# A change to a kernel

A Trainium2 kernel in raw Bass. Each change is traced through the code before it is run; then its result is given, and at the end why.

## The inputs

From the reference program:

~~~python
kernel_name = 'mk_sandwich_d1_jaxref_r8_cf1b76'
~~~

The reference program's inputs, by name, type and shape:

~~~text
L0_attn_x: float32 [16, 256, 256]
L0_attn_W_Q: float32 [16, 256, 128]
L0_attn_W_K: float32 [16, 256, 128]
L0_attn_W_V: float32 [16, 256, 128]
L0_attn_W_O: float32 [16, 128, 256]
L0_attn_b_Q: float32 [16, 128]
L0_attn_b_K: float32 [16, 128]
L0_attn_b_V: float32 [16, 128]
L0_attn_b_O: float32 [256]
L0_ffn_gate_W_packed: int32 [2048, 128]
L0_ffn_gate_scales: float32 [2048, 8]
L0_ffn_up_W_packed: int32 [2048, 128]
L0_ffn_up_scales: float32 [2048, 8]
L0_ffn_down_W_packed: int32 [256, 1024]
L0_ffn_down_scales: float32 [256, 64]
~~~

## The kernel

This version passes the check below. Parts that the changes do not touch are left out, as marked.

~~~python
import concourse.bass as bass
from concourse import mybir
from contextlib import ExitStack
F32 = mybir.dt.float32
F32R = mybir.dt.float32r
I32 = mybir.dt.int32
F16 = mybir.dt.float16
ALU = mybir.AluOpType
ACT = mybir.ActivationFunctionType
P = 128
D = 256
KT = D // P
HEADS = 16
E = 128
SEQ = 256
CHUNK = 512
TT = CHUNK // P
TOKENS = 16 * SEQ
NCH = TOKENS // CHUNK
HG = 4
EPS = 1e-5
MASKED = -100000.0 * float(E) ** 0.5
SCALE = float(E) ** -0.5
# ... lines 24 to 29 stand in the diff
    def __init__(self, sem, value=0):
        self.sem, self.value = sem, value
    def add(self, ins, by=1):
# ... lines 33 to 39 stand in the diff
        def sem(name):
            return ctx.enter_context(nc.semaphore(name))
        wq_p = [sb(f"wq_{s}", [P, HEADS, KT, E], F32R) for s in ("hi", "lo")]
# ... lines 43 to 49 stand in the diff
        bias_v = sb("bias_v", [P, HEADS])
        bias_o = sb("bias_o", [P, D])
        mask = sb("mask", [P, SEQ])
        ident = sb("ident", [P, P])
        power = sb("power", [P, TT])
        x_in = sb("x_in", [P, TT, D])
        x_res = sb("x_res", [P, TT, D])
        xn = sb("xn", [P, TT, D])
        xnT = [sb(f"xnT_{s}", [P, KT, CHUNK], F32R) for s in ("hi", "lo")]
# ... lines 59 to 67 stand in the diff
        stats = sb("stats", [P, TT, 6])
        mv = sb("mv", [P, TT, 2])
        var_eps = sb("var_eps", [P, TT])
        rstd = sb("rstd", [P, TT])
        token = sb("token", [P, 2])
        FB, UB = 3, 3
        fbank = [ctx.enter_context(nc.psum_tensor(f"fbank{i}", [P, 512], F32)) for i in range(FB)]
        ubank = [ctx.enter_context(nc.psum_tensor(f"ubank{i}", [P, 512], F32)) for i in range(UB)]
        obank = [ctx.enter_context(nc.psum_tensor(f"obank{i}", [P, 2, D], F32)) for i in range(2)]
# ... lines 77 to 82 stand in the diff
        s_res_used = sem("residual_added")
        s_stored = sem("x1_stored")
# ... lines 85 to 87 left out
        s_xn = sem("xn_ready")
# ... lines 89 to 98 left out
        s_out = sem("out_ready")
        s_out_used = sem("out_evacuated")
# ... lines 101 to 116 stand in the diff
        FULL0 = KT + 2
        def step_plan(j):
            plan = [("q", j + 1), ("k", j + 1)]
            if j == HEADS - 2:
                plan += [("xT", kt) for kt in range(KT)]
            plan += [("pT", j)]
            if j % HG == 0:
# ... lines 124 to 132 left out
        for j, what in order:
            if what[0] in FULLS:
                group = j // HG if what[0] == "v" else 0
                place[what + (group,)] = len(place)
        assert len(place) == FPC
        def full_index(kind, n, group=0):
            return place[(kind, n, group)]
        block = ctx.enter_context(nc.Block())
# ... lines 141 to 175 stand in the diff
                if bias is None:
                    return act.activation(dst, bank, ACT.Copy)
                return act.activation(dst, bank, ACT.Identity, bias=bias)
            def full(n, dst, bank, bias=None):
                act.wait_ge(s_full, n + 1)
# ... lines 181 to 187 stand in the diff
                               scale=-1.0, accum_out=sums[i][b][:, 1:2]).then_inc(s_exp, 1)
            for kt in range(KT):
                full(kt, xnT[0][:, kt, :], fbank[kt % FB][:])
            act.wait_ge(s_bias, 64)
            full(KT, qT[0][0][:], fbank[KT % FB][:], bias_q[:, 0:1])
# ... lines 193 to 201 stand in the diff
                        n = c * FPC + (FULL0 + i)
                        h = m % HEADS
                        if kind == "q":
                            full(n, qT[h % 2][0][:], bank, bias_q[:, h:h + 1])
                        elif kind == "k":
                            full(n, kT[h % 2][0][:], bank, bias_k[:, h:h + 1])
                        elif kind == "v":
                            full(n, v[0][:, m, :], bank)
                        elif kind == "z":
# ... lines 211 to 213 left out
                    elif kind == "pT":
                        for b in range(2):
# ... lines 216 to 224 stand in the diff
                nc.tensor.matmul(out, a[0], b[0], start=start, stop=False, skip_group_check=skip)
                nc.tensor.matmul(out, a[0], b[1], start=False, stop=False, skip_group_check=skip)
                return nc.tensor.matmul(out, a[1], b[0], start=False, stop=stop,
                                        skip_group_check=skip)
# ... lines 229 to 241 left out
            def scores(i, b, bank):
                q, k = qT[i], kT[i]
                o = b * SEQ
                three(bank[:, 0:P], [p[:, o:o + P] for p in q], [p[:, o:o + P] for p in k],
                      True, True)
                three(bank[:, P:384], [p[:, o + P:o + SEQ] for p in q],
                      [p[:, o:o + SEQ] for p in k], True, True).then_inc(s_scores, 1)
            pe.wait_ge(s_const, 3)
            pe.wait_ge(s_xn, 1)
# ... lines 251 to 257 stand in the diff
                    bank_free(n)
                for kt in range(KT):
                    last = three(fbank[n % FB][:], [p[:, 0, kt, :] for p in w],
                                 [p[:, kt, :] for p in xnT], kt == 0, kt == KT - 1)
# ... lines 262 to 265 left out
            with pe.Fori(0, NCH) as c:
                base = c * FPC
                for j, what in order:
                    kind, m = what
                    if kind in FULLS:
                        i = full_index(kind, m, j // HG if kind == "v" else 0)
                        bank = fbank[(FULL0 + i) % FB]
                        n = base + (FULL0 + i)
# ... lines 274 to 280 stand in the diff
                    elif kind == "xT":
                        bank_free(n)
                        if m == 0:
                            pe.wait_ge(s_xn, c + 2)
# ... lines 285 to 291 stand in the diff
                                         [p[:, kt, m * P:(m + 1) * P] for p in xnT],
                                         [p[:, j:j + HG, kt, :] for p in wv_p],
                                         kt == 0, kt == KT - 1)
                        last.then_inc(s_full, 1)
                    elif kind == "scores":
                        pe.wait_ge(s_lo, base + (FULL0 + full_index("k", m) + 1))
                        for b in range(2):
                            u = 2 * m + b
                            if m == HEADS:
                                pe.wait_ge(s_pT_lo, c * UPC + (UPC - 1 + b))
                            elif u >= UB:
                                pe.wait_ge(s_pT_lo, c * UPC + (u - UB + 1))
                            scores(h % 2, b, ubank[(u % UPC) % UB])
                    elif kind == "pT":
# ... lines 306 to 312 stand in the diff
                            nc.tensor.transpose(bank[:, 2 * P:384], pr[:, 2 * P:384],
                                                ident[:]).then_inc(s_pT, 1)
                    elif kind == "z":
                        bank_free(n)
                        if m % HG == 0:
                            pe.wait_ge(s_lo, base + (FULL0 + full_index("v", TT - 1, m // HG) + 1))
                        e0 = (m % HG) * E
                        for b in range(2):
                            pe.wait_ge(s_pT_lo, c * UPC + (2 * m + b + 1))
                            o = b * SEQ
                            three(bank[:, o:o + SEQ], [p[:, 2 * b, e0:e0 + E] for p in v],
                                  [p[:, 0:SEQ] for p in pT[b]], True, False)
                            last = three(bank[:, o + P:o + SEQ],
                                         [p[:, 2 * b + 1, e0:e0 + E] for p in v],
                                         [p[:, SEQ:384] for p in pT[b]], False, True)
                        last.then_inc(s_full, 1)
                    elif kind == "out":
# ... lines 330 to 336 stand in the diff
                                         [p[:, m, :] for p in wo_p],
                                         m == 0 and t % 2 == 0, m == HEADS - 1, skip=True)
                        if m == HEADS - 1:
                            last.then_inc(s_out, 1)
        @block.vector
        def _(dve):
            chain = Tally(s_dve)
            def after(ins, loop=None):
                chain.add(ins)
                dve.wait_ge(s_dve, chain.value if loop is None else loop + chain.value)
            def full(n, dst, hi, bank, bias=None):
                dve.wait_ge(s_hi, n + 1)
                if bias is None:
                    ins = dve.tensor_tensor(dst, bank, hi.bitcast(F32), ALU.subtract)
                else:
                    ins = dve.scalar_tensor_tensor(dst, bank, bias, hi.bitcast(F32),
                                                   ALU.add, ALU.subtract)
                ins.then_inc(s_lo, 1)
            def mask_scores(u, i, b, bank):
                dve.wait_ge(s_scores, u + 1)
# ... lines 357 to 363 stand in the diff
            def normalise(u, i, b, loop):
# ... lines 365 to 371 stand in the diff
                for i in (t, t + 1):
                    last = dve.bn_stats(stats[:, i, :], src[:, i, :])
                after(last, loop)
# ... lines 375 to 384 left out
            def finish_x1(part, c, loop):
# ... lines 386 to 392 left out
                elif part == 4:
                    dve.wait_ge(s_xres, c * 16 + 16)
                    dve.tensor_tensor(xn[:], xn[:], x_res[:], ALU.add).then_inc(s_res_used, 1)
            def norm_next_x(part, c, loop):
                if part in (0, 1):
                    dve.wait_ge(s_x, c * 16 + 32)
                    stats_of(x_in, 2 * part, loop)
                    if part == 1:
                        moments()
                elif part in (2, 3):
                    dve.wait_ge(s_rstd, c * 2 + 3)
                    dve.wait_ge(s_stored, c * 16 + 16)
# ... lines 405 to 410 stand in the diff
                stats_of(x_in, t, None)
            moments()
            dve.wait_ge(s_rstd, 1)
            for t in (0, 2):
                last = standardise(xn, x_in, t)
            last.then_inc(s_xn, 1)
            for kt in range(KT):
                full(kt, xnT[1][:, kt, :], xnT[0][:, kt, :], fbank[kt % FB][:])
            dve.wait_ge(s_bias, 64)
            full(KT, qT[0][1][:], qT[0][0][:], fbank[KT % FB][:], bias_q[:, 0:1])
            full(KT + 1, kT[0][1][:], kT[0][0][:], fbank[(KT + 1) % FB][:], bias_k[:, 0:1])
            dve.wait_ge(s_const, 3)
            for b in range(2):
# ... lines 424 to 430 stand in the diff
                loop = c * per_step
                for j, what in order:
                    kind, m = what
                    h = m % HEADS
                    if kind in FULLS:
                        i = full_index(kind, m, j // HG if kind == "v" else 0)
# ... lines 437 to 442 left out
                        elif kind == "v":
                            full(n, v[1][:, m, :], v[0][:, m, :], bank)
                        elif kind == "z":
                            full(n, zT[1][:], zT[0][:], bank, bias_v[:, h:h + 1])
                            if j < 5:
# ... lines 448 to 453 stand in the diff
                        for b in range(2):
                            u = 2 * m + b
                            dve.wait_ge(s_pT_hi, c * UPC + (u + 1))
                            dve.tensor_tensor(pT[b][1][:], ubank[u % UB][:, 0:384],
                                              pT[b][0][:].bitcast(F32),
                                              ALU.subtract).then_inc(s_pT_lo, 1)
# ... lines 460 to 476 left out
        def _(pool):
# ... lines 478 to 481 left out
            pool.affine_select(out=ident[:], in_=ident[:], compare_op=ALU.not_equal, fill=1.0,
                               base=0, pattern=[[-1, P]], channel_multiplier=1).then_inc(s_const, 1)
# ... lines 484 to 487 left out
            chain = Tally(s_pool, 2)
            def roots(count, loop):
                pool.wait_ge(s_var, count)
                pool.sem_inc(s_pool_held, 1)
                chain.add(pool.tensor_scalar(var_eps[:], mv[:, :, 1], EPS, 1.0, ALU.add, ALU.mult))
# ... lines 493 to 533 stand in the diff
        x_res = sb("x1_res", [P, TT, D])
        xn = sb("x1n", [P, TT, D])
        y = sb("y", [P, TT, D])
        xnT = [sb(f"x1nT_{s}", [P, KT, CHUNK], F32R) for s in ("hi", "lo")]
        sq = [sb(f"sq{i}", [P, CHUNK]) for i in range(2)]
        th = [sb(f"th{i}", [P, CHUNK]) for i in range(2)]
        act_v = [sb(f"inter{i}", [P, CHUNK]) for i in range(2)]
        iT = [[sb(f"iT{i}_{s}", [P, CHUNK], F32R) for s in ("hi", "lo")] for i in range(4)]
# ... lines 542 to 544 left out
        rstd = sb("rstd2", [P, TT])
        token = sb("token2", [P, 2])
# ... lines 547 to 561 stand in the diff
        s_rstd = sem("rstd2_ready")
        s_xn = sem("x1n_ready")
# ... lines 564 to 572 left out
        s_iT_lo = sem("inter_lo")
        s_down = sem("down_ready")
# ... lines 575 to 591 stand in the diff
            if j == NT - 2:
                return [("xT", 0), ("down", j), ("gu", j + 2)]
            return [("gu", j + 2), ("down", j)]
        order = [(j, what) for j in range(NT) for what in plan(j)]
        block = ctx.enter_context(nc.Block())
# ... lines 597 to 610 stand in the diff
                if c is NCH - 1:
                    sp.dma_start(x_in[:], x1_v[:, 0:TT, :]).then_inc(s_x, 16)
                else:
                    sp.dma_start(x_in[:], x1_v[:, bass.ds((c + 1) * TT, TT), :]).then_inc(s_x, 16)
            def finish(c):
                sp.wait_ge(s_y, c + 1)
                sp.dma_start(out_v[:, bass.ds((c - 1) * TT, TT), :], y[:]).then_inc(s_stored, 16)
            def residual(c):
                sp.dma_start(x_res[:], x1_v[:, bass.ds(c * TT, TT), :]).then_inc(s_xres, 16)
            look_ahead(0)
            sp.wait_ge(s_y, 1)
# ... lines 622 to 630 left out
            sp.wait_ge(s_stored, 16 + NCH * 16)
        @block.scalar
        def _(act):
            def x_hi(kt, count):
                act.wait_ge(s_xT, count)
                act.activation(xnT[0][:, kt, :], (gbank, hbank)[kt][2][:],
                               ACT.Copy).then_inc(s_xT_hi, 1)
            def square(n, j):
                act.wait_ge(s_gu, n + 1)
                act.activation(sq[j % 2][:], gbank[slot(j)][:], ACT.Square).then_inc(s_sq, 1)
            def tanh(n, j):
                act.wait_ge(s_arg, n + 1)
                act.activation(th[j % 2][:], th[j % 2][:], ACT.Tanh,
                               scale=GELU_C * GELU_A).then_inc(s_tanh, 1)
# ... lines 645 to 655 stand in the diff
            tanh(0, 0)
            square(1, 1)
            inter_hi(0, 0)
            tanh(1, 1)
            with act.Fori(0, NCH) as c:
                base = c * NT
# ... lines 662 to 669 left out
                act.wait_ge(s_stored, c * 16 + 16)
# ... lines 671 to 675 left out
        def _(pe):
            def three(out, a, b, start, stop, skip=False):
                nc.tensor.matmul(out, a[0], b[0], start=start, stop=False, skip_group_check=skip)
                nc.tensor.matmul(out, a[0], b[1], start=False, stop=False, skip_group_check=skip)
                return nc.tensor.matmul(out, a[1], b[0], start=False, stop=stop,
                                        skip_group_check=skip)
            def transpose_x(count):
                pe.wait_ge(s_xn, count)
                for kt in range(KT):
                    bank = (gbank, hbank)[kt][2]
                    for t in range(TT):
                        last = nc.tensor.transpose(bank[:, t * P:(t + 1) * P],
                                                   xn[:, t, kt:D:KT], ident[:])
# ... lines 689 to 703 stand in the diff
                base = c * NT
                for j, (kind, m) in order:
                    if kind == "xT":
                        pe.wait_ge(s_inter, base + (m + NT - 1))
                        transpose_x(c + 2)
                    elif kind == "gu":
                        if m == NT:
                            pe.wait_ge(s_xT_lo, c * KT + 2 * KT)
                            pe.wait_ge(s_inter, base + NT)
                        elif 3 <= m < NT:
                            pe.wait_ge(s_inter, base + (m - 2))
                        gate_up(m)
                    else:
                        pe.wait_ge(s_iT_hi, base + (m + 1))
                        pe.wait_ge(s_iT_lo, base + (m + 1))
# ... lines 719 to 727 stand in the diff
        @block.vector
        def _(dve):
            chain = Tally(s_dve)
            def after(ins, loop=None):
                chain.add(ins)
                dve.wait_ge(s_dve, chain.value if loop is None else loop + chain.value)
# ... lines 734 to 747 left out
            def finish_y(part, c, loop):
# ... lines 749 to 756 left out
                else:
                    t = 2 * (part - 4)
                    dve.wait_ge(s_xres, c * 16 + 16)
# ... lines 760 to 763 left out
            def norm_next_x(part, c, loop):
                if part in (0, 1):
                    dve.wait_ge(s_x, c * 16 + 32)
# ... lines 767 to 769 left out
                elif part in (2, 3):
                    dve.wait_ge(s_rstd, c * 2 + 3)
                    last = standardise(xn, x_in, 2 * (part - 2))
                    if part == 3:
                        last.then_inc(s_xn, 1)
            def x_lo(kt, count):
                dve.wait_ge(s_xT_hi, count)
                dve.tensor_tensor(xnT[1][:, kt, :], (gbank, hbank)[kt][2][:],
                                  xnT[0][:, kt, :].bitcast(F32), ALU.subtract).then_inc(s_xT_lo, 1)
            def argument(n, j):
                dve.wait_ge(s_sq, n + 1)
                dve.scalar_tensor_tensor(th[j % 2][:], sq[j % 2][:], 1.0 / GELU_A,
                                         gbank[slot(j)][:], ALU.add, ALU.mult).then_inc(s_arg, 1)
            def gated(n, j, loop):
                dve.wait_ge(s_tanh, n + 1)
                after(dve.scalar_tensor_tensor(act_v[j % 2][:], th[j % 2][:], 1.0,
                                               gbank[slot(j)][:], ALU.add, ALU.mult), loop)
# ... lines 787 to 814 stand in the diff
            dve.wait_ge(s_rstd, 1)
            for t in (0, 2):
                last = standardise(xn, x_in, t)
            last.then_inc(s_xn, 1)
            for kt in range(KT):
                x_lo(kt, kt + 1)
# ... lines 821 to 823 left out
            per_step = NT + 6
            start = chain.value
            with dve.Fori(0, NCH) as c:
                base = c * NT
                loop = c * per_step
                for j, (kind, m) in order:
# ... lines 830 to 832 left out
                    elif kind == "gu":
                        if m >= 2:
                            argument(base + m, m)
                            dve.wait_ge(s_iT_lo, base + (m - 1))
# ... lines 837 to 845 left out
        def _(pool):
            pool.memset(power[:], -0.5).then_inc(s_pool, 1)
            pool.memset(ident[:], 0.0).then_inc(s_const, 1)
            pool.memset(token[:, 1:2], 0.0).then_inc(s_stored, 16)
            pool.wait_ge(s_const, 1)
            pool.affine_select(out=ident[:], in_=ident[:], compare_op=ALU.not_equal, fill=1.0,
                               base=0, pattern=[[-1, P]], channel_multiplier=1).then_inc(s_const, 1)
            chain = Tally(s_pool, 1)
            def roots(count, loop):
                pool.wait_ge(s_var, count)
                pool.sem_inc(s_pool_held, 1)
                chain.add(pool.tensor_scalar(var_eps[:], mv[:, :, 1], EPS, 1.0, ALU.add, ALU.mult))
                pool.wait_ge(s_pool, chain.value if loop is None else loop + chain.value)
                pool.tensor_tensor(rstd[:], var_eps[:], power[:], ALU.pow).then_inc(s_rstd, 1)
            def inter_lo(n, j):
# ... lines 861 to 872 stand in the diff
                base = c * NT
                for j, (kind, m) in order:
                    if kind == "gu":
                        inter_lo(base + (m - 1), m - 1)
                        if j == 1:
                            roots(c * 2 + 2, c * 2)
# ... lines 879 to 919 stand in the diff
~~~

## The check

Each version is built for the chip and then run in the instruction-level simulator with its race detector on. The run must end, and the outputs must be finite and agree with the reference within bounds. A version can fail by a data race, a semaphore race, a deadlock, NaN or inf, wrong values, a read of memory that it has not written, or a refusal by the build. The simulator fills memory that was never written with NaN and refuses most reads of bytes that still belong to an earlier tile.

## Change 1, to the kernel above

~~~diff
--- before.py
+++ after.py
@@ -24,6 +24,8 @@
 MLP = 2048
 NT = MLP // P
 BLK = 32
+PIECES = 3 * NT
+PPS = PIECES // NCH
 GELU_C = 0.7978845608028654
 GELU_A = 0.044715
 class Tally:
@@ -33,7 +35,11 @@
         ins.then_inc(self.sem, by)
         self.value += by
         return self.value
-def attention_phase(nc, x_v, wq, wk, wv, wo, bq, bk, bv, bo, x1_v):
+PAIRS = [pair for h in range(0, HEADS, HG) for pair in (
+    (("q", h), ("k", h)), (("v", h), ("v", h + 1)), (("v", h + 2), ("v", h + 3)),
+    (("q", h + 1), ("k", h + 1)), (("o", h), ("o", h + 1)), (("q", h + 2), ("k", h + 2)),
+    (("q", h + 3), ("k", h + 3)), (("o", h + 2), ("o", h + 3)))]
+def attention_phase(nc, x_v, w_pairs, bq, bk, bv, bo, words_v, scales_v, x1_v, w4_v):
     with ExitStack() as ctx:
         def sb(name, shape, dt=F32):
             return ctx.enter_context(nc.sbuf_tensor(name, shape, dt))
@@ -43,7 +49,7 @@
         wk_p = [sb(f"wk_{s}", [P, HEADS, KT, E], F32R) for s in ("hi", "lo")]
         wv_p = [sb(f"wv_{s}", [P, HEADS, KT, E], F32R) for s in ("hi", "lo")]
         wo_p = [sb(f"wo_{s}", [P, HEADS, D], F32R) for s in ("hi", "lo")]
-        RAW = 3
+        RAW = 2
         raw = sb("w_raw", [P, RAW, 2, D])
         bias_q = sb("bias_q", [P, HEADS])
         bias_k = sb("bias_k", [P, HEADS])
@@ -59,9 +65,14 @@
         qT = [[sb(f"qT{i}_{s}", [P, CHUNK], F32R) for s in ("hi", "lo")] for i in range(2)]
         kT = [[sb(f"kT{i}_{s}", [P, CHUNK], F32R) for s in ("hi", "lo")] for i in range(2)]
         v = [sb(f"v_{s}", [P, TT, HG * E], F32R) for s in ("hi", "lo")]
-        probs = [[sb(f"probs{i}{b}", [P, 384]) for b in range(2)] for i in range(2)]
+        probs = [sb(f"probs{b}", [P, 384]) for b in range(2)]
         pT = [[sb(f"pT{b}_{s}", [P, 384], F32R) for s in ("hi", "lo")] for b in range(2)]
         zT = [sb(f"zT_{s}", [P, CHUNK], F32R) for s in ("hi", "lo")]
+        words = sb("words", [P, P], I32)
+        spread = sb("spread", [P, P], I32)
+        scale = sb("scale", [P, P])
+        w4 = sb("w4", [P, 2, P])
+        w4_p = [[sb(f"w4_{i}{s}", [P, 2, P], F32R) for s in ("hi", "lo")] for i in range(2)]
         nmax = [[sb(f"nmax{i}{b}", [P, 2]) for b in range(2)] for i in range(2)]
         sums = [[sb(f"sums{i}{b}", [P, 2]) for b in range(2)] for i in range(2)]
         rsum = [sb(f"rsum{b}", [P, 2]) for b in range(2)]
@@ -77,6 +88,11 @@
         s_w = [sem(f"w_loaded{i}") for i in range(RAW)]
         s_w_split = sem("w_split")
         s_bias = sem("bias_loaded")
+        s_words = sem("words_loaded")
+        s_w4 = sem("w4_dequantised")
+        s_w4_hi = sem("w4_hi")
+        s_w4_lo = sem("w4_lo")
+        s_w4_stored = sem("w4_stored")
         s_const = sem("const_ready")
         s_x = sem("x_loaded")
         s_xres = sem("x_res_loaded")
@@ -101,16 +117,11 @@
         s_dve_held = sem("dve_held")
         s_pool_held = sem("pool_held")
         s_dve = sem("dve_chain")
-        pairs = []
-        for h in range(0, HEADS, HG):
-            pairs += [((wq, wq_p, h), (wk, wk_p, h)), ((wv, wv_p, h), (wv, wv_p, h + 1)),
-                      ((wv, wv_p, h + 2), (wv, wv_p, h + 3)),
-                      ((wq, wq_p, h + 1), (wk, wk_p, h + 1)), ((wo, wo_p, h), (wo, wo_p, h + 1)),
-                      ((wq, wq_p, h + 2), (wk, wk_p, h + 2)),
-                      ((wq, wq_p, h + 3), (wk, wk_p, h + 3)),
-                      ((wo, wo_p, h + 2), (wo, wo_p, h + 3))]
-        def split_count(w, h):
-            return 1 + [any(m[0] is w and m[2] == h for m in pair) for pair in pairs].index(True)
+        parts_of = {"q": wq_p, "k": wk_p, "v": wv_p, "o": wo_p}
+        def split_count(kind, h):
+            return 1 + [(kind, h) in pair for pair in PAIRS].index(True)
+        W4_SLOTS = [5, 6, 7, 11, 12, 13]
+        assert len(W4_SLOTS) == PPS
         FPC = 2 * HEADS + HEADS + (HEADS // HG) * TT + KT
         assert FPC % FB == 0
         UPC = 2 * HEADS
@@ -141,35 +152,15 @@
         @block.sync
         def _(sp):
             sp.dma_start(x_in[:], x_v[:, 0:TT, :]).then_inc(s_x, 16)
-            for n, pair in enumerate(pairs):
+            for n in range(len(PAIRS)):
                 if n >= RAW:
                     sp.wait_ge(s_w_split, n - RAW + 1)
-                for i, (w, _, h) in enumerate(pair):
-                    if w is wo:
-                        dst, src = raw[:, n % RAW, i, :], w[h, :, :]
-                    else:
-                        dst = raw[:, n % RAW, i, :].rearrange("p (k e) -> p k e", k=KT)
-                        src = w[h, :, :].rearrange("(k p) e -> p k e", p=P)
-                    sp.dma_start(dst, src).then_inc(s_w[n % RAW], 16)
+                sp.dma_start(raw[:, n % RAW], w_pairs[n]).then_inc(s_w[n % RAW], 16)
                 if n == RAW - 1:
-                    sp.dma_start(bias_o[:], bo.partition_broadcast(P)).then_inc(s_bias, 16)
                     for dst, src in ((bias_q, bq), (bias_k, bk), (bias_v, bv)):
                         sp.dma_start(dst[:], src[:, :]).then_inc(s_bias, 16)
-            sp.dma_start(x_res[:], x_v[:, 0:TT, :]).then_inc(s_xres, 16)
-            def finish(c):
-                sp.wait_ge(s_res_used, c + 1)
-                sp.dma_start(x1_v[:, bass.ds(c * TT, TT), :], xn[:]).then_inc(s_stored, 16)
-            with sp.Fori(0, NCH - 1) as c:
-                sp.wait_ge(s_xn, c + 1)
-                sp.dma_start(x_in[:], x_v[:, bass.ds((c + 1) * TT, TT), :]).then_inc(s_x, 16)
-                finish(c)
-                sp.dma_start(x_res[:], x_v[:, bass.ds(c * TT, TT), :]).then_inc(s_xres, 16)
-            sp.wait_ge(s_xn, NCH)
-            sp.dma_start(x_in[:], x_v[:, 0:TT, :]).then_inc(s_x, 16)
-            finish(NCH - 1)
-            sp.dma_start(x_res[:], x_v[:, bass.ds((NCH - 1) * TT, TT), :]).then_inc(s_xres, 16)
-            finish(NCH)
-            sp.wait_ge(s_stored, (NCH + 1) * 16)
+                    sp.dma_start(bias_o[:], bo.partition_broadcast(P)).then_inc(s_bias, 16)
+                    sp.dma_start(x_res[:], x_v[:, 0:TT, :]).then_inc(s_xres, 16)
         @block.scalar
         def _(act):
             def split_hi(dst, bank, bias=None):
@@ -181,7 +172,7 @@
                 split_hi(dst, bank, bias).then_inc(s_hi, 1)
             def exps(u, i, b):
                 act.wait_ge(s_masked, u + 1)
-                pr = probs[i][b]
+                pr = probs[b]
                 act.activation(pr[:, 0:P], pr[:, 0:P], ACT.Exp, bias=nmax[i][b][:, 0:1],
                                scale=-1.0, accum_out=sums[i][b][:, 0:1])
                 act.activation(pr[:, P:384], pr[:, P:384], ACT.Exp, bias=nmax[i][b][:, 1:2],
@@ -193,9 +184,33 @@
             full(KT + 1, kT[0][0][:], fbank[(KT + 1) % FB][:], bias_k[:, 0:1])
             for b in range(2):
                 exps(b, 0, b)
+            def finish(c):
+                act.wait_ge(s_res_used, c + 1)
+                act.dma_start(x1_v[:, bass.ds(c * TT, TT), :], xn[:]).then_inc(s_stored, 16)
+            def w4_store(n, k):
+                act.wait_ge(s_w4_lo, n + 2)
+                for part in range(2):
+                    act.dma_start(w4_v[part][:, bass.ds(n, 1)],
+                                  w4_p[k % 2][part][:].unsqueeze(1)).then_inc(s_w4_stored, 16)
+            def w4_hi(n, k):
+                act.wait_ge(s_w4, n + 1)
+                act.wait_ge(s_w4_stored, n * 32 + 32)
+                act.activation(w4_p[k % 2][0][:], w4[:], ACT.Copy).then_inc(s_w4_hi, 1)
+            def w4_load(n):
+                act.dma_start(words[:], words_v[:, bass.ds(n * P, P)]).then_inc(s_words, 16)
+                act.dma_start(scale[:], scales_v[:, bass.ds(n * P, P)].unsqueeze(1).broadcast_to(
+                    [P // 16, 16, P])).then_inc(s_words, 16)
             with act.Fori(0, NCH) as c:
                 for j, what in order:
                     kind, m = what
+                    if kind == "q" and j == 0:
+                        act.wait_ge(s_xn, c + 1)
+                        act.dma_start(x_in[:],
+                                      x_v[:, bass.ds((c + 1) * TT, TT), :]).then_inc(s_x, 16)
+                    if kind == "q" and j == 6:
+                        finish(c)
+                        act.dma_start(x_res[:],
+                                      x_v[:, bass.ds(c * TT, TT), :]).then_inc(s_xres, 16)
                     if kind in FULLS:
                         i = full_index(kind, m, j // HG if kind == "v" else 0)
                         bank = fbank[(FULL0 + i) % FB][:]
@@ -216,9 +231,21 @@
                             u = 2 * m + b
                             act.wait_ge(s_pT, c * UPC + (u + 1))
                             split_hi(pT[b][0][:], ubank[u % UB][:, 0:384]).then_inc(s_pT_hi, 1)
+                        for k, at in enumerate(W4_SLOTS):
+                            if j == at + 2:
+                                w4_store(c * PPS + k, k)
+                        for k, at in enumerate(W4_SLOTS):
+                            if j == at + 1:
+                                w4_hi(c * PPS + k, k)
+                        for k, at in enumerate(W4_SLOTS):
+                            if j == at:
+                                w4_load(c * PPS + k)
                     elif kind == "scores":
                         for b in range(2):
                             exps(c * UPC + (2 * m + b), m % 2, b)
+            finish(NCH)
+            act.wait_ge(s_stored, (NCH + 1) * 16)
+            act.wait_ge(s_w4_stored, (PIECES + 2 - 1) * 32)
         @block.tensor
         def _(pe):
             def three(out, a, b, start, stop, skip=False):
@@ -251,7 +278,7 @@
             for kt in range(KT):
                 transpose_x(kt, kt, fbank[kt % FB])
             pe.wait_ge(s_lo, KT)
-            pe.wait_ge(s_w_split, split_count(wk, 0))
+            pe.wait_ge(s_w_split, split_count("k", 0))
             for m, w in ((0, wq_p), (1, wk_p)):
                 n = KT + m
                 if n >= FB:
@@ -274,7 +301,7 @@
                     h = m % HEADS
                     if kind in ("q", "k"):
                         if kind == "q" and m < HEADS:
-                            pe.wait_ge(s_w_split, split_count(wk, m))
+                            pe.wait_ge(s_w_split, split_count("k", m))
                         if kind == "q" and m == HEADS:
                             pe.wait_ge(s_lo, base + (FULL0 + full_index("xT", KT - 1) + 1))
                         project(n, bank[:], wq_p if kind == "q" else wk_p, h, False)
@@ -285,7 +312,7 @@
                         transpose_x(n, m, bank)
                     elif kind == "v":
                         if m == 0:
-                            pe.wait_ge(s_w_split, split_count(wv, j + HG - 1))
+                            pe.wait_ge(s_w_split, split_count("v", j + HG - 1))
                         bank_free(n)
                         for kt in range(KT):
                             last = three(bank[:].rearrange("p (h e) -> p h e", h=HG),
@@ -306,7 +333,7 @@
                         for b in range(2):
                             u = 2 * m + b
                             bank = ubank[u % UB]
-                            pr = probs[m % 2][b]
+                            pr = probs[b]
                             pe.wait_ge(s_probs, c * UPC + (u + 1))
                             nc.tensor.transpose(bank[:, 0:P], pr[:, 0:P], ident[:])
                             nc.tensor.transpose(bank[:, P:2 * P], pr[:, P:2 * P], ident[:])
@@ -330,7 +357,7 @@
                         pe.wait_ge(s_lo, base + (FULL0 + full_index("z", m) + 1))
                         if m == 0:
                             pe.wait_ge(s_out_used, c + 1)
-                        pe.wait_ge(s_w_split, split_count(wo, m))
+                        pe.wait_ge(s_w_split, split_count("o", m))
                         for t in range(TT):
                             last = three(obank[t // 2][:, t % 2, :],
                                          [p[:, t * P:(t + 1) * P] for p in zT],
@@ -357,7 +384,7 @@
                 dve.sem_inc(s_dve_held, 1)
                 for lo, hi, part in ((0, P, 0), (P, 384, 1)):
                     last = dve.tensor_tensor_reduce(
-                        out=probs[i][b][:, lo:hi], in0=bank[:, lo:hi],
+                        out=probs[b][:, lo:hi], in0=bank[:, lo:hi],
                         in1=mask[:, SEQ - (hi - lo):SEQ], scale=-SCALE, scalar=3.0e38,
                         op0=ALU.add, op1=ALU.min, accum_out=nmax[i][b][:, part:part + 1])
                 last.then_inc(s_masked, 1)
@@ -365,7 +392,7 @@
                 dve.wait_ge(s_exp, u + 1)
                 after(dve.reciprocal(rsum[b][:], sums[i][b][:]), loop)
                 for lo, hi, part in ((0, P, 0), (P, 384, 1)):
-                    last = dve.tensor_scalar_mul(probs[i][b][:, lo:hi], probs[i][b][:, lo:hi],
+                    last = dve.tensor_scalar_mul(probs[b][:, lo:hi], probs[b][:, lo:hi],
                                                  rsum[b][:, part:part + 1])
                 last.then_inc(s_probs, 1)
             def stats_of(src, t, loop):
@@ -405,6 +432,23 @@
                     last = standardise(xn, x_in, 2 * (part - 2))
                     if part == 3:
                         last.then_inc(s_xn, 1)
+            def dequantise(n, loop):
+                dve.wait_ge(s_words, n * 32 + 32)
+                after(dve.tensor_scalar(spread[:], words[:], 0xF0, 12, ALU.bitwise_and,
+                                        ALU.logical_shift_left), loop)
+                after(dve.scalar_tensor_tensor(spread[:], words[:], 0xF, spread[:],
+                                               ALU.bitwise_and, ALU.bitwise_or), loop)
+                dve.tensor_scalar(words[:], spread[:], 0x80008, 12, ALU.bitwise_and,
+                                  ALU.logical_shift_left)
+                after(dve.tensor_scalar(spread[:], spread[:], 0x70007, 9, ALU.bitwise_and,
+                                        ALU.logical_shift_left), loop)
+                after(dve.tensor_tensor(spread[:], spread[:], words[:], ALU.bitwise_or), loop)
+                dve.wait_ge(s_w4_lo, n + 1)
+                pair = spread[:].bitcast(F16).rearrange("p (w r) -> p r w", r=2)
+                for r in range(2):
+                    last = dve.scalar_tensor_tensor(w4[:, r, :], pair[:, r, :], 16384.0,
+                                                    scale[:], ALU.mult, ALU.mult)
+                last.then_inc(s_w4, 1)
             dve.memset(token[:, 0:1], 0.0).then_inc(s_out_used, 1)
             dve.wait_ge(s_x, 16)
             for t in (0, 2):
@@ -424,7 +468,7 @@
                 mask_scores(b, 0, b, ubank[b])
             for b in range(2):
                 normalise(b, 0, b, None)
-            per_step = 2 * HEADS + 6
+            per_step = 2 * HEADS + 6 + 4 * PPS
             start = chain.value
             with dve.Fori(0, NCH) as c:
                 base = c * FPC
@@ -448,6 +492,9 @@
                                 finish_x1(j, c, loop)
                             elif 8 <= j < 12:
                                 norm_next_x(j - 8, c, loop)
+                            for k, at in enumerate(W4_SLOTS):
+                                if j == at:
+                                    dequantise(c * PPS + k, loop)
                         else:
                             full(n, xnT[1][:, m, :], xnT[0][:, m, :], bank)
                     elif kind == "pT":
@@ -493,41 +540,52 @@
                 pool.wait_ge(s_pool, chain.value if loop is None else loop + chain.value)
                 pool.tensor_tensor(rstd[:], var_eps[:], power[:], ALU.pow).then_inc(s_rstd, 1)
             roots(1, None)
-            for n, pair in enumerate(pairs):
-                pool.wait_ge(s_w[n % RAW], 32 * (n // RAW + 1))
+            def w4_lo(n, k):
+                pool.wait_ge(s_w4_hi, n + 1)
+                pool.tensor_tensor(w4_p[k % 2][1][:], w4[:], w4_p[k % 2][0][:].bitcast(F32),
+                                   ALU.subtract).then_inc(s_w4_lo, 1)
+            pool.memset(token[:, 0:1], 0.0).then_inc(s_w4_lo, 1)
+            pool.memset(token[:, 1:2], 0.0).then_inc(s_w4_stored, 32)
+            for n, pair in enumerate(PAIRS):
+                pool.wait_ge(s_w[n % RAW], 16 * (n // RAW + 1))
                 views = []
-                for i, (w, parts, h) in enumerate(pair):
+                for i, (kind, h) in enumerate(pair):
                     src = raw[:, n % RAW, i, :]
-                    if w is not wo:
+                    if kind != "o":
                         src = src.rearrange("p (k e) -> p k e", k=KT)
-                    views.append((src, parts[0][:, h], parts[1][:, h]))
+                    views.append((src, parts_of[kind][0][:, h], parts_of[kind][1][:, h]))
                 for src, hi, lo in views:
                     chain.add(pool.tensor_copy(hi, src))
                 pool.wait_ge(s_pool, chain.value)
                 for src, hi, lo in views:
                     last = pool.tensor_tensor(lo, src, hi.bitcast(F32), ALU.subtract)
                 last.then_inc(s_w_split, 1)
-            with pool.Fori(0, NCH) as c:
-                roots(c * 2 + 2, c * 2)
-                roots(c * 2 + 3, c * 2)
-            roots(NCH * 2 + 2, NCH * 2 - 2)
-def mlp_phase(nc, x1_v, packed, scales, out_v):
+                if n == len(PAIRS) // 4 - 1:
+                    roots(2, None)
+                elif n == len(PAIRS) // 2 - 1:
+                    w4_lo(0, 0)
+                elif n == 3 * len(PAIRS) // 4 - 1:
+                    w4_lo(1, 1)
+                    w4_lo(2, 2)
+                    roots(3, None)
+            for k in range(3, PPS):
+                w4_lo(k, k)
+            base = chain.value - 2
+            with pool.Fori(1, NCH) as c:
+                roots(c * 2 + 2, c * 2 + (base - chain.value))
+                for k in range(3):
+                    w4_lo(c * PPS + k, k)
+                roots(c * 2 + 3, c * 2 + (base - chain.value + 1))
+                for k in range(3, PPS):
+                    w4_lo(c * PPS + k, k)
+            roots(NCH * 2 + 2, None)
+def mlp_phase(nc, x1_v, w4_v, out_v):
     with ExitStack() as ctx:
         def sb(name, shape, dt=F32):
             return ctx.enter_context(nc.sbuf_tensor(name, shape, dt))
         def sem(name):
             return ctx.enter_context(nc.semaphore(name))
-        wg_p = [sb(f"wg_{s}", [P, KT, MLP], F32R) for s in ("hi", "lo")]
-        wu_p = [sb(f"wu_{s}", [P, KT, MLP], F32R) for s in ("hi", "lo")]
-        wd_p = [sb(f"wd_{s}", [P, NT, D], F32R) for s in ("hi", "lo")]
-        WORDS = MLP * D // 2 // P
-        PW = 512
-        words = [sb(f"words{i}", [P, PW], I32) for i in range(3)]
-        scale = [sb(f"scale{i}", [P, PW]) for i in range(3)]
-        spread = sb("spread", [P, PW], I32)
-        signs = sb("signs", [P, PW], I32)
-        codes = sb("codes", [P, PW], I32)
-        wfull = [sb(f"wfull{i}", [P, 2, PW]) for i in range(2)]
+        w4 = [sb(f"w4all_{s}", [P, PIECES, 2, P], F32R) for s in ("hi", "lo")]
         ident = sb("ident2", [P, P])
         power = sb("power2", [P, TT])
         x_in = sb("x1_in", [P, TT, D])
@@ -547,15 +605,12 @@
         gbank = [ctx.enter_context(nc.psum_tensor(f"gbank{i}", [P, 512], F32)) for i in range(3)]
         hbank = [ctx.enter_context(nc.psum_tensor(f"hbank{i}", [P, 512], F32)) for i in range(3)]
         obank = [ctx.enter_context(nc.psum_tensor(f"dbank{i}", [P, 2, D], F32)) for i in range(2)]
-        s_words = [sem(f"words_loaded{i}") for i in range(3)]
+        s_w4 = [sem(f"w4_loaded{q}") for q in range(NT // 2)]
         s_const = sem("const2_ready")
         s_pool = sem("pool2_chain")
         s_dve = sem("dve2_chain")
         s_dve_held = sem("dve2_held")
         s_pool_held = sem("pool2_held")
-        s_wfull = sem("weights_dequantised")
-        s_w_hi = sem("weights_hi")
-        s_w_lo = sem("weights_lo")
         s_x = sem("x1_loaded")
         s_xres = sem("x1_res_loaded")
         s_var = sem("variance2_ready")
@@ -575,17 +630,6 @@
         s_down_used = sem("down_evacuated")
         s_y = sem("y_ready")
         s_stored = sem("out_stored")
-        pieces = [(m, i) for i in range(WORDS // PW) for m in range(3)]
-        def parts(n):
-            m, i = pieces[n]
-            if m < 2:
-                return [[p[:, r, i * PW:(i + 1) * PW] for p in (wg_p, wu_p)[m]]
-                        for r in range(2)]
-            pairs = PW // D
-            return [[p[:, 2 * pairs * i + r:2 * pairs * (i + 1):2, :] for p in wd_p]
-                    for r in range(2)]
-        def like(src, dst):
-            return src if len(dst.shape) == 2 else src.rearrange("p (t h) -> p t h", h=D)
         def slot(j):
             return (j % NT) % 3
         def plan(j):
@@ -597,14 +641,10 @@
         @block.sync
         def _(sp):
             sp.dma_start(x_in[:], x1_v[:, 0:TT, :]).then_inc(s_x, 16)
-            for n, (m, i) in enumerate(pieces):
-                if n >= 3:
-                    sp.wait_ge(s_wfull, n - 2)
-                sp.dma_start(words[n % 3][:],
-                             packed[m][:, i * PW:(i + 1) * PW]).then_inc(s_words[n % 3], 16)
-                sp.dma_start(scale[n % 3][:],
-                             scales[m][:, i * PW:(i + 1) * PW].unsqueeze(1).broadcast_to(
-                                 [P // 16, 16, PW])).then_inc(s_words[n % 3], 16)
+            for q in range(NT // 2):
+                for part in range(2):
+                    sp.dma_start(w4[part][:, q * 6:q * 6 + 6], w4_v[part][:, q * 6:q * 6 + 6]
+                                 ).then_inc(s_w4[q], 16)
             sp.dma_start(x_res[:], x1_v[:, 0:TT, :]).then_inc(s_xres, 16)
             def look_ahead(c):
                 sp.wait_ge(s_xn, c + 1)
@@ -645,11 +685,6 @@
             def inter_hi(n, j):
                 act.wait_ge(s_inter, n + 1)
                 act.activation(iT[j % 4][0][:], act_v[j % 2][:], ACT.Copy).then_inc(s_iT_hi, 1)
-            for n in range(len(pieces)):
-                act.wait_ge(s_wfull, n + 1)
-                for r, dst in enumerate(parts(n)):
-                    last = act.activation(dst[0], like(wfull[n % 2][:, r, :], dst[0]), ACT.Copy)
-                last.then_inc(s_w_hi, 1)
             for kt in range(KT):
                 x_hi(kt, kt + 1)
             square(0, 0)
@@ -689,15 +724,17 @@
                     last.then_inc(s_xT, 1)
             def gate_up(j):
                 i = j % NT
-                for w, banks in ((wg_p, gbank), (wu_p, hbank)):
+                if i % 2 == 0:
+                    pe.wait_ge(s_w4[i // 2], 32)
+                for up, banks in ((0, gbank), (1, hbank)):
                     for kt in range(KT):
-                        last = three(banks[slot(j)][:], [p[:, kt, i * P:(i + 1) * P] for p in w],
+                        n = 6 * (i // 2) + 2 * (i % 2) + up
+                        last = three(banks[slot(j)][:], [p[:, n, kt, :] for p in w4],
                                      [p[:, kt, :] for p in xnT], kt == 0, kt == KT - 1)
                 last.then_inc(s_gu, 1)
             pe.wait_ge(s_const, 2)
             transpose_x(1)
             pe.wait_ge(s_xT_lo, KT)
-            pe.wait_ge(s_w_lo, len(pieces))
             gate_up(0)
             gate_up(1)
             with pe.Fori(0, NCH) as c:
@@ -719,9 +756,10 @@
                         if m == 0:
                             pe.wait_ge(s_down_used, c + 1)
                         for t in range(TT):
-                            last = three(obank[t // 2][:, t % 2, :],
-                                         [p[:, t * P:(t + 1) * P] for p in iT[m % 4]],
-                                         [p[:, m, :] for p in wd_p],
+                            out = obank[t // 2][:, t % 2, :].rearrange("p (h e) -> p h e", e=P)
+                            n = 6 * (m // 2) + 4
+                            last = three(out, [p[:, t * P:(t + 1) * P] for p in iT[m % 4]],
+                                         [p[:, n:n + 2, m % 2, :] for p in w4],
                                          m == 0 and t % 2 == 0, m == NT - 1, skip=True)
                         if m == NT - 1:
                             last.then_inc(s_down, 1)
@@ -787,28 +825,6 @@
                 dve.scalar_tensor_tensor(act_v[j % 2][:], act_v[j % 2][:], 0.5,
                                          hbank[slot(j)][:], ALU.mult, ALU.mult).then_inc(s_inter, 1)
             dve.memset(y[:], 0.0).then_inc(s_down_used, 1)
-            def dequantise(n):
-                w = words[n % 3][:]
-                dve.wait_ge(s_words[n % 3], 32 * (n // 3 + 1))
-                if n >= 2:
-                    dve.wait_ge(s_w_lo, n - 1)
-                after(dve.tensor_scalar(spread[:], w, 0xF0, 12, ALU.bitwise_and,
-                                        ALU.logical_shift_left))
-                after(dve.scalar_tensor_tensor(spread[:], w, 0xF, spread[:], ALU.bitwise_and,
-                                               ALU.bitwise_or))
-                dve.tensor_scalar(signs[:], spread[:], 0x80008, 12, ALU.bitwise_and,
-                                  ALU.logical_shift_left)
-                after(dve.tensor_scalar(codes[:], spread[:], 0x70007, 9, ALU.bitwise_and,
-                                        ALU.logical_shift_left))
-                after(dve.tensor_tensor(codes[:], codes[:], signs[:], ALU.bitwise_or))
-                pair = codes[:].bitcast(F16).rearrange("p (w r) -> p r w", r=2)
-                for r in range(2):
-                    last = dve.scalar_tensor_tensor(wfull[n % 2][:, r, :], pair[:, r, :], 16384.0,
-                                                    scale[n % 3][:], ALU.mult, ALU.mult)
-                last.then_inc(s_wfull, 1)
-            for n in range(len(pieces)):
-                dequantise(n)
-            dve.wait_ge(s_x, 16)
             for t in (0, 2):
                 stats_of(x_in, t, None)
             moments()
@@ -861,12 +877,6 @@
                 pool.wait_ge(s_iT_hi, n + 1)
                 pool.tensor_tensor(iT[j % 4][1][:], act_v[j % 2][:], iT[j % 4][0][:].bitcast(F32),
                                    ALU.subtract).then_inc(s_iT_lo, 1)
-            for n in range(len(pieces)):
-                pool.wait_ge(s_w_hi, n + 1)
-                for r, dst in enumerate(parts(n)):
-                    last = pool.tensor_tensor(dst[1], like(wfull[n % 2][:, r, :], dst[1]),
-                                              dst[0].bitcast(F32), ALU.subtract)
-                last.then_inc(s_w_lo, 1)
             roots(1, None)
             inter_lo(0, 0)
             with pool.Fori(0, NCH) as c:
@@ -879,41 +889,48 @@
                         elif j == 8:
                             roots(c * 2 + 3, c * 2)
             roots(NCH * 2 + 2, NCH * 2 - 2)
-def block_kernel(nc, x, wq, wk, wv, wo, bq, bk, bv, bo, packed, scales, out):
+def block_kernel(nc, x, w_pairs, bq, bk, bv, bo, words, scales, out):
     x_v = x.rearrange("b (t p) d -> p (b t) d", p=P)
     out_v = out.rearrange("b (t p) d -> p (b t) d", p=P)
     x1 = nc.dram_tensor("x1_scratch", (TOKENS + CHUNK, D), F32, kind="Internal").ap()
     x1_v = x1.rearrange("(t p) d -> p t d", p=P)
-    attention_phase(nc, x_v, wq, wk, wv, wo, bq, bk, bv, bo, x1_v)
-    mlp_phase(nc, x1_v[:, TT:, :], packed, scales, out_v)
-_INS = ["L0_attn_x", "L0_attn_W_Q", "L0_attn_W_K", "L0_attn_W_V", "L0_attn_W_O",
-        "L0_attn_b_Q", "L0_attn_b_K", "L0_attn_b_V", "L0_attn_b_O",
-        "L0_ffn_gate_W_packed", "L0_ffn_gate_scales", "L0_ffn_up_W_packed", "L0_ffn_up_scales",
-        "L0_ffn_down_W_packed", "L0_ffn_down_scales"]
+    w4_v = [nc.dram_tensor(f"w4_{s}_scratch", (P, PIECES, 2, P), F32R, kind="Internal").ap()
+            for s in ("hi", "lo")]
+    attention_phase(nc, x_v, w_pairs, bq, bk, bv, bo, words, scales, x1_v, w4_v)
+    mlp_phase(nc, x1_v[:, TT:, :], w4_v, out_v)
 def kernel(**inputs):
     import numpy as _np
     import concourse.bacc as _bacc
     from concourse import mybir as _mybir
     from concourse.bass_utils import run_bass_kernel_spmd as _run
     nc = _bacc.Bacc("TRN2", target_bir_lowering=False, num_devices=1)
-    laid = {name: _np.asarray(inputs[name]) for name in _INS}
-    for name in ("L0_attn_b_Q", "L0_attn_b_K", "L0_attn_b_V"):
-        laid[name] = laid[name].T
-    tiles = _np.arange(MLP).reshape(MLP // (2 * P), P, 2).transpose(0, 2, 1).reshape(MLP)
-    for name in ("L0_ffn_gate_W_packed", "L0_ffn_gate_scales",
-                 "L0_ffn_up_W_packed", "L0_ffn_up_scales"):
-        laid[name] = laid[name][tiles].T
-    for name in ("L0_ffn_down_W_packed", "L0_ffn_down_scales"):
-        w = laid[name]
-        groups = MLP // (2 * P)
-        laid[name] = w.reshape(D, groups, -1).transpose(2, 1, 0).reshape(-1, groups * D)
+    given = {name.removeprefix("L0_"): _np.asarray(a) for name, a in inputs.items()}
+    heads = {kind: given[f"attn_W_{kind.upper()}"] for kind in "qkvo"}
+    for kind in "qkv":
+        heads[kind] = heads[kind].reshape(HEADS, KT, P, E).transpose(0, 2, 1, 3)
+    pairs = _np.stack([_np.stack([heads[kind][h].reshape(P, D) for kind, h in pair], axis=1)
+                       for pair in PAIRS])
+    q = NT // 2
+    def columns(kind):
+        gate, up = (given[f"ffn_{m}_{kind}"].reshape(q, P, 2, -1).transpose(3, 0, 2, 1)
+                    for m in ("gate", "up"))
+        down = given[f"ffn_down_{kind}"].reshape(2, P, q, -1).transpose(3, 2, 0, 1)
+        gate_up = _np.stack([gate, up], axis=3).reshape(gate.shape[0], q, 4, P)
+        return _np.concatenate([gate_up, down], axis=2).reshape(gate.shape[0], PIECES * P)
+    laid = {
+        "x": _np.concatenate([given["attn_x"], given["attn_x"][:CHUNK // SEQ]]),
+        "w_pairs": pairs,
+        "b_Q": given["attn_b_Q"].T, "b_K": given["attn_b_K"].T, "b_V": given["attn_b_V"].T,
+        "b_O": given["attn_b_O"],
+        "words": columns("W_packed"), "scales": columns("scales"),
+    }
     arrays, aps = {}, []
-    for name in _INS:
-        a = _np.ascontiguousarray(laid[name])
+    for name, a in laid.items():
+        a = _np.ascontiguousarray(a)
         arrays[f"in_{name}"] = a
         aps.append(nc.dram_tensor(f"in_{name}", a.shape, _mybir.dt.from_np(a.dtype),
                                   kind="ExternalInput").ap())
     out = nc.dram_tensor("out_0", (16, SEQ, D), _mybir.dt.float32, kind="ExternalOutput").ap()
-    block_kernel(nc, *aps[:9], [aps[9], aps[11], aps[13]], [aps[10], aps[12], aps[14]], out)
+    block_kernel(nc, *aps, out)
     r = _run(nc, [arrays], core_ids=[0])
     return r.results[0]["out_0"]
~~~

### Trace

**1. Hunks.**
- Constants: `PIECES` = 48, `PPS` = 48 // 8 = 6.
- `PAIRS`: 32 pairs, moved to module level.
- SBUF: `RAW` 3 to 2; `probs` loses its first index; new `words`, `spread`, `scale`, `w4`, `w4_p`.
- Semaphores: new `s_words`, `s_w4`, `s_w4_hi`, `s_w4_lo`, `s_w4_stored`.
- Sync: one DMA per pair; the x loads and x1 stores leave it.
- Scalar: takes over those DMAs and adds `w4_load`, `w4_hi`, `w4_store`.
- Tensor: `split_count` by kind; `probs[b]`.
- Vector: `dequantise`; `per_step` grows by `4 * PPS`.
- Pool: `w4_lo`; `roots` calls moved among the splits; loop `Fori(1, NCH)`; last `roots(..., None)`.
- MLP: weights come from `w4_v` through `s_w4[q]`; the scalar, vector and pool weight loops are removed.
- Host layout: `w_pairs`, padded `x`, `words`, `scales`.

**2. SBUF space.** Attention, bytes per partition: weights 131072, raw 4096, biases 1216, mask/ident/power 1552, three x tiles 12288, xnT 8192, qT and kT 16384, v 16384, probs 3072, pT 6144, zT 4096, words/spread/scale 1536, w4 1024, w4_p 4096, small tiles about 250. The sum is about 211400, below about 208 KiB. It fits, apart from padding not shown.

**3. Single `probs`.** Can the mask write of head j+1 hit `probs[b]` while the transposes of head j read it? Scores for u = 2j+3 wait for `s_pT_lo` at u - UB + 1 = 2j+1, which needs unit 2j's transpose. The item `("pT", j)` must therefore precede that scores item on the tensor queue, or the passing kernel would hang. Matmuls complete in program order, so `s_scores` covers the transposes. Closed by `dve.wait_ge(s_scores, u + 1)`.

**4. w4 pipeline counts.** n=0: load at j=5, dequantise at j=5 waits `s_words` 32 and `s_w4_lo` 1 (pool memset). `w4_hi(0)` at j=6 waits `s_w4` 1 and `s_w4_stored` 32 (memset). Store 0 at j=7 waits `s_w4_lo` 2. n=1: hi at j=7 waits stored 64, and store 0 is issued just before it in the same slot. Middle, c=3, k=0, n=18: store 17 went out at j=15 of the previous trip; hi waits 608 = 32 + 18*32. Last: 49*32 = 1568, equal to `(PIECES + 2 - 1) * 32`. Is `words` overwritten early? `w4_hi(n-1)` waits `s_w4` before `w4_load(n)` in scalar order. Counts agree.

**5. Deadlock in the first trip.** Pool stops at n=7 for `roots(2)`: this needs head work through j=1, at most q2/k2 (split 6). At n=15, `w4_lo(0)` needs j=6, so q7/k7 (split 15). At n=23, `w4_lo(2)` needs j=8, q9/k9 (split 20), and `roots(3)` needs j=9, q10/k10 (split 22). Dequantise 2 at j=7 waits for `w4_lo(1)`, which needs only splits 16 to 23 before it. No cycle here.

**6. Vector chain.** `dequantise` makes four `after` calls, matching `4 * PPS`. The write of `spread` behind the unwaited read of it into `words` is a write after a read on the same engine, by an instruction that itself reads `spread` and overwrites it in place. Queue order alone does not settle it, and no wait or explicit drain stands between the two; it is likely accepted here.

**7. Token.** Vector and Pool both memset `token[:, 0:1]`. Pool's comes after `roots(1, None)`, which waits `s_var` 1. Vector produces that after its own memset, in queue order. Ordered.

**8. Pool chain.** `Tally(s_pool, 2)`; `roots(1)` gives 3, 64 split copies give 67, `roots(2)` and `roots(3)` give 69, so `base` = 67. First roots in the loop: offset 2c - 2, chain 70; at c=1 it waits 70, and the actual count after the add is 70. Second: 67 - 70 + 1 = -2, chain 71, waits 71. At c=2 the first waits 72, actual 72. At c=7 the second waits 83, actual 83.

The last is `roots(NCH * 2 + 2, None)`. Chain becomes 72 in Python, and the wait is `s_pool >= 72`. The real count before the add is already 83, so the wait passes before `tensor_scalar(var_eps...)` completes. The following `tensor_tensor(rstd[:], var_eps[:], power[:], ALU.pow)` reads `var_eps` with no completion wait behind its writer. The old call passed 14 and gave 70 + 14 = 84, the true count. The Trainium skill (GPSIMD Engine Reference) says consecutive Pool instructions are no barrier between Q7 cores. Each core here reads its own partitions, so the chip may give the right value, but the ordering by semaphore is gone. A same-engine race is likely to be reported; it is not certain.

**9. MLP vector prologue.** The removed block of `dequantise` ends with `dve.wait_ge(s_x, 16)`. No added line restores it. What remains is `dve.memset(y[:], 0.0)`, then `for t in (0, 2): stats_of(x_in, t, None)`. `x_in` is written by `sp.dma_start(x_in[:], x1_v[:, 0:TT, :]).then_inc(s_x, 16)` in the same block.

Is there another order? `stats_of` as printed runs `bn_stats` and then `after`, which waits on `s_dve` only. The waits that `dequantise` had on `s_words`, `s_w_lo` and the like are also removed. The first vector wait on `s_x` is in `norm_next_x`, at `c * 16 + 32`, inside the loop. The DMA skill page gives about 2 µs of fixed cost before a DMA's data is confirmed. The read of `x_in` is ordered against that DMA by nothing, and comes after one memset only. `standardise(xn, x_in, t)` waits `s_rstd`, which descends from those same statistics and not from the DMA.

**10. Other MLP places.** `s_w4[q]` gets 2*16 and is waited at 32 in `gate_up` for even i; pieces 6q to 6q+5 cover gate, up and down for tiles 2q and 2q+1, and down m reads after `gate_up(m)` in tensor order. `w4_v` in DRAM is covered by the final `act.wait_ge(s_w4_stored, 1568)` before the block ends. Padded `x` has 18 batches, 36 tiles, so `(c+1)*TT` at c=7 ends at 36. In bounds.

**11. Weighing.** The missing `s_x` wait leaves an SBUF read against an unordered DMA write on every schedule. The stale Pool count at the end of attention comes earlier and is the same class, a read of `var_eps` unordered with its write. If values were compared instead, stale `x_in` would spoil chunk 0. The race detector should stop first, on a data race.

Verdict before the run: it fails with a data race (chance of passing: 3 in 100).

### Result

The version was refused by the build.

~~~text
ValueError: only gpsimd can initiate dmas that cast (dtypes that differ, or float32r to float32r), but attempted to cast in_=AP(tensor=SBTensorHandle(name='w4_0hi', shape=VecI64([128, 2, 128]), dtype=dt.float32r, base_partition=0, manual_sbuf_range=None, manual_base_name=None, donated_from=None), offset=0, ap=[[256, 128], [1, 1], [128, 2], [1, 128]], const_val=None, runtime_checks=(), dep_tracking_offset=None) to out=AP(tensor=DRamTensorHandle(name='w4_hi_scratch', shape=VecI64([128, 48, 2, 128]), dtype=dt.float32r, base_partition=0, manual_sbuf_range=None, manual_base_name=None, donated_from=None), offset=RuntimeValue(val=BinaryOp(left=RuntimeValue(val=BinaryOp(left=RuntimeValue(val=RegisterHandles(handles=(RegisterHandle(name="Activation_Activation___fori_137_i_snap_140", engine=Activation),)), min_val=0, max_val=7, guaranteed_mod_val=0, out_of_modulus=1), right=RuntimeValue(val=6, min
  line 899, in block_kernel: attention_phase(nc, x_v, w_pairs, bq, bk, bv, bo, words, scales, x1_v, w4_v)
  line 164, in attention_phase: @block.scalar
  line 236, in _: w4_store(c * PPS + k, k)
  line 193, in w4_store: act.dma_start(w4_v[part][:, bass.ds(n, 1)],
~~~

## Trying a fix

The message, cut inside the destination's offset, refuses a scalar-queue DMA from `w4_0hi` to `w4_hi_scratch`: both are float32r, which counts as a cast, and only gpsimd may cast. Change 1 set this off by declaring `w4_p` and the scratch `F32R` and storing with `act.dma_start`. The MLP load into `w4all_hi` and `w4all_lo` has the same slip on `sp`. The parts are already rounded by their compute writes, so the transfer needs only equal float32 types: an `F32` scratch and `bitcast(F32)` on the SBUF sides. Issuing from gpsimd would burden Pool's ordered queue. The refusal hid steps 9 and 8: the lost `s_x` wait, and the last `roots`, which waits for 72 where the recount gives 84, hence offset 12 = `NCH * 2 - 4`.

~~~diff
--- before.py
+++ after.py
@@ -192,5 +192,6 @@
                 for part in range(2):
                     act.dma_start(w4_v[part][:, bass.ds(n, 1)],
-                                  w4_p[k % 2][part][:].unsqueeze(1)).then_inc(s_w4_stored, 16)
+                                  w4_p[k % 2][part][:].bitcast(F32).unsqueeze(1)
+                                  ).then_inc(s_w4_stored, 16)
             def w4_hi(n, k):
                 act.wait_ge(s_w4, n + 1)
@@ -579,5 +580,5 @@
                 for k in range(3, PPS):
                     w4_lo(c * PPS + k, k)
-            roots(NCH * 2 + 2, None)
+            roots(NCH * 2 + 2, NCH * 2 - 4)
 def mlp_phase(nc, x1_v, w4_v, out_v):
     with ExitStack() as ctx:
@@ -644,5 +645,6 @@
             for q in range(NT // 2):
                 for part in range(2):
-                    sp.dma_start(w4[part][:, q * 6:q * 6 + 6], w4_v[part][:, q * 6:q * 6 + 6]
+                    sp.dma_start(w4[part][:, q * 6:q * 6 + 6].bitcast(F32),
+                                 w4_v[part][:, q * 6:q * 6 + 6]
                                  ).then_inc(s_w4[q], 16)
             sp.dma_start(x_res[:], x1_v[:, 0:TT, :]).then_inc(s_xres, 16)
@@ -826,4 +828,5 @@
                                          hbank[slot(j)][:], ALU.mult, ALU.mult).then_inc(s_inter, 1)
             dve.memset(y[:], 0.0).then_inc(s_down_used, 1)
+            dve.wait_ge(s_x, 16)
             for t in (0, 2):
                 stats_of(x_in, t, None)
@@ -895,5 +898,5 @@
     x1 = nc.dram_tensor("x1_scratch", (TOKENS + CHUNK, D), F32, kind="Internal").ap()
     x1_v = x1.rearrange("(t p) d -> p t d", p=P)
-    w4_v = [nc.dram_tensor(f"w4_{s}_scratch", (P, PIECES, 2, P), F32R, kind="Internal").ap()
+    w4_v = [nc.dram_tensor(f"w4_{s}_scratch", (P, PIECES, 2, P), F32, kind="Internal").ap()
             for s in ("hi", "lo")]
     attention_phase(nc, x_v, w_pairs, bq, bk, bv, bo, words, scales, x1_v, w4_v)
~~~

Both ends of each w4 DMA are now float32, so neither queue casts and the bits reach the MLP unchanged. The vector engine waits for `x_in`, and the last Pool wait asks for 84, which the chain reaches, so it cannot hang. No space is added. The main risk is a build rule that wants float32r matmul operands written by a float32r producer, which the float32 load is not. A fault in the left-out lines or the new host layout is a smaller risk. Chance of passing: 70 in 100.

The patched version passed the check.

The run confirms that the float32 transfers pass the build, that the feared producer rule did not stop them, and that the `s_x` wait and the Pool wait for 84 are reached; the patched version was not run on a chip. The patch cures the refusal and gives up no part of the change. The hunks were run only together, so neither ordering repair is proven to have been needed by the check.

## Why change 1 failed

The deciding rule is also on the Trainium skill's DMA page: a float32r source is read as float32, so a float32r destination always casts, and casting belongs to SWDGE. A float32r source and a float32r destination therefore count as a cast although their dtypes are equal. Before the change no DMA in the printed lines touched a float32r tile: head weights landed in `raw` as float32, MLP weights as int32 words with float32 scales, and compute instructions wrote the `F32R` parts on chip. The patched transfers copy the bytes as they stand, and the matmuls still read `F32R` tiles.

The trace in hindsight. No step tested the dtypes of the DMA operands. Step 4 followed `w4_store` only through its counts, and step 10 checked the MLP load for `s_w4[q]`, piece indices and order; both took the copies as legal. Step 1 listed neither the DRAM dtype nor a cast. It also said that the x loads leave the sync queue, but the first loads of `x_in` and `x_res` stay there; only the later ones move to scalar. The printed `F32R` on `w4_p`, on `w4` and on the scratch tensors, together with the issuing names `act` and `sp`, was enough under the DMA page's rule.

The two faults that the trace did name are real in the printed lines: the count in step 8 and the lost wait in step 9. The patched version has neither. The failing version was never simulated, and no version with only these two faults was run, so the detector's verdict on them is not known. Step 11 erred in ranking a data race first, because a refusal by the build comes before any simulated race. Step 5's "splits 16 to 23" are pair indices; as split counts they are 17 to 24. They are also not all that `w4_lo(1)` needs: it waits for `w4_hi(1)` at j=7 too.

To carry over. When a change adds a DMA, check the dtype of both ends against the issuing engine: dtypes that differ are a cast, a float32r destination counts as one even from a float32r source, and only gpsimd may issue a DMA that casts. Settle such build rules before ranking any race.
